# A change to a kernel

A Trainium2 kernel in raw Bass. Each change is traced through the code before it is run; then its result is given, and at the end why.

## The inputs

From the reference program:

~~~python
kernel_name = 'mk_cond_resid_d2_seqx_r2_2d6c65'
~~~

The reference program's inputs, by name, type and shape:

~~~text
x: float32 [16, 512, 512]
cond_1024: float32 [16, 512]
L0_cond_base_up: float32 [512, 512]
L0_cond_base_down: float32 [512, 512]
L0_cond_ln_gamma: float32 [512]
L0_cond_ln_beta: float32 [512]
L0_cond_W1: float32 [512, 512]
L0_cond_bias1: float32 [512]
L0_cond_W2: float32 [512, 16384]
L0_cond_bias2: float32 [16384]
L1_cond_Wx: float32 [512, 512]
L1_cond_Wh: float32 [512, 512]
L1_cond_b: float32 [512]
~~~

## The kernel

This version passes the check below.

~~~python
from contextlib import ExitStack
import concourse.bass as bass
from concourse import mybir
P = 128
F32 = mybir.dt.float32
F32R = mybir.dt.float32r
F16 = mybir.dt.float16
U32 = mybir.dt.uint32
ALU = mybir.AluOpType
ACT = mybir.ActivationFunctionType
AX = mybir.AxisListType
RANK = 8
LN_EPS = 1e-5
PARTS = 2
H_SCALE = 2.0 ** 15
W_TOP = 2.0 ** 14
W_LEAST = 2.0 ** -26
GROUPS = 2
REPS = 2
HI, LO = 0, 1
PASSES = ((HI, HI), (HI, LO), (LO, HI))
BULK_BANKS = 6
IDLE_MM = 3
BANK_U = 0
BANK_MID = (1, 2, 3, 1)
BANK_V = 0
BANK_OUT = (2, 3, 1, 2)
BANK_XW = (4, 5, 1, 3)
BANK_ROW = 4
BANK_UP = (4, 5, 2, 3)
BANK_IDLE = 0
SQ = 32
WARM_MM = 12
def portions(costs, shares):
    total, out, i, at = sum(costs), [], 0, 0.0
    for n in range(len(shares)):
        first, end = i, total * sum(shares[:n + 1]) / sum(shares)
        while i < len(costs) and at + costs[i] / 2 <= end:
            at += costs[i]
            i += 1
        out.append((first, i if n < len(shares) - 1 else len(costs)))
    return out
def first_items(kt):
    items = [(m, k, p) for m in range(kt - 1) for k in range(kt) for p in range(len(PASSES))]
    items += [(m, g, -1 - w) for m in range(kt - 1) for g in range(GROUPS) for w in (HI, LO)]
    items += [(kt - 1, k, p) for k in range(kt) for p in range(len(PASSES))]
    return items + [(kt - 1, g, -1 - w) for g in range(GROUPS) for w in (HI, LO)]
def dense_items(kt, rank):
    main = [[(m, k, p) for k in range(kt) for p in range(len(PASSES))] for m in range(kt)]
    low = [[(m, g, -1 - w) for g in range(GROUPS) for w in (HI, LO)] for m in range(kt)]
    if rank:
        items = main[0] + main[1] + low[0] + main[2][:6] + low[1] + main[2][6:] + low[2] + main[3] + low[3]
        return items
    else:
        items = main[0][:9] + main[1][:9] + main[0][9:] + main[1][9:]
    for m in range(2, kt):
        items += main[m]
    return items
FIRST_SLOT = -21
XT_AT = (-21, -17, -8, -7)
XHI_AT = (-20, -16, -7, -6)
XLO_AT = (-6, -5, -4, -3)
X1LO_SLOT = (18, 20, 22, 23)
U_SLOT = (-2, -2, -2, -1)
V_SLOT = (10, 10, 10, 11)
MID_SLOTS = (-1, (0.6,) + (1,) * 10)
OUT_SLOTS = (11, (0.6,) + (1,) * 10)
XW_SLOTS = (22, (1,) * 8)
Y_SLOT = (3, 4, 7, 9)
STREAM = 39
PE_FILL = {6: (0,), 7: (1,), 8: (2,), 9: (3,), 10: (4,), 11: (5,), 13: (-2,), 21: (6,), 22: (7,), 23: (8,), 27: (12,),
           28: (13,), 29: (10,), 30: (14,), 31: (15,), 32: (16,), 33: (17, 18), 34: (19,), 35: (20, 21), 36: (22,),
           37: (23,)}
ACT_FILL = {3: (-20, -16), 4: (-7, -6), 14: (-2,), 22: (6,), 23: (7,), 24: (8,), 30: (10,), 35: (19,), 36: (20,),
            37: (21,)}
DVE_FILL = {2: (-21, -17), 3: (-8, -7), 4: (-6, -5), 5: (-4, -3), 14: (-1,), 15: (0,), 16: (1,), 23: (7,), 25: (8,),
            26: (9,), 31: (11,), 32: (12,), 33: (13,), 34: (18,), 35: (19,), 36: (20,), 37: (21,), 38: (23,)}
FIRST_TAIL = 24
WH_HI_AT, WH_LO_AT, WX_HI_AT = 0, 1, 35
def build(nc: bass.Bass, x, cond, down, up, gamma, beta, w1, bias1, w2, bias2, wx, wh, b, y):
    B, T, D = x.shape
    KT = D // P
    TC = 512 // B
    NC = T // TC
    HT = KT // 2
    COLS = B * TC
    GB = B // GROUPS
    GC = GB * TC
    QUARTER = D * RANK
    W2C = P * RANK
    HALVES = 2 * 4 * KT
    assert COLS == 512 and GB * RANK * REPS == P and NC % 2 == 0 and KT == 4 and TC == 32
    with ExitStack() as ctx:
        def sb(name, shape, dt=F32):
            return ctx.enter_context(nc.sbuf_tensor(name, shape, dt))
        def psum(name, shape, dt=F32):
            return ctx.enter_context(nc.psum_tensor(name, shape, dt))
        def sem(name):
            return ctx.enter_context(nc.semaphore(name))
        down_s = sb("down_s", [P, 2, KT, D], F32R)
        up_s = sb("up_s", [P, 2, KT, D], F32R)
        wx_s = sb("wx_s", [P, 2, KT, D], F32R)
        wh_s = sb("wh_s", [P, PARTS, KT, D], F16)
        a2_s = sb("a2_s", [P, KT, GROUPS, P], F32R)
        b1_s = sb("b1_s", [P, KT, GROUPS, P], F32R)
        b2_s = sb("b2_s", [P, 2, GROUPS, D], F32R)
        a1_s = sb("a1_s", [P, 2, GROUPS, D], F32R)
        RING = 4
        work = sb("work", [P, RING + 2, KT * 512])
        xw = work[:, 2:4, :].rearrange("p s (k n) -> p s k n", k=KT)
        xn = work[:, 4, :].rearrange("p (b k q) -> p b k q", b=B, k=KT)
        yn = work[:, 2:4, :].rearrange("p s (b k q) -> p s b k q", b=B, k=KT)
        x1 = [work[:, s, :].rearrange("p (k n) -> p k n", k=KT) for s in (5, 0, 1)]
        up_f, down_f, wx_f = [work[:, s, :].rearrange("p (k n) -> p k n", k=KT) for s in range(3)]
        wh_f = work[:, RING + 1, :].rearrange("p (k n) -> p k n", k=KT)
        act_x = sb("act_x", [P, 2, KT, COLS], F32R)
        act_s = sb("act_s", [P, 2, KT, COLS], F32R)
        mid_s = sb("mid_s", [P, 2, KT, COLS], F32R)
        gel = sb("gel", [P, 2, COLS])
        both = sb("both", [P // 2, COLS])
        rank = sb("rank", [P // 2, COLS])
        rank_s = sb("rank_s", [P, COLS], F32R)
        mask = sb("mask", [P // 2, COLS], U32)
        mask_b = sb("mask_b", [P, 2, GB])
        mask_i = sb("mask_i", [P, GB], U32)
        ident = sb("ident", [P, P])
        z = sb("z", [P, KT, B])
        hf = sb("hf", [P, 4, KT, B])
        hs = sb("hs", [P, KT, PARTS, B], F16)
        seen = sb("seen", [P, 1])
        h0T = sb("h0T", [P, KT, B])
        z0s = sb("z0s", [P, KT, B])
        wmax = sb("wmax", [P, 3])
        top = sb("top", [1, 2])
        exp_bits = sb("exp_bits", [1, 1])
        top_i = sb("top_i", [1, 1], U32)
        sc1 = sb("sc1", [1, 3])
        ones = sb("ones", [1, P])
        scl = sb("scl", [P, 3])
        w_scale, fwd, inv = scl[:, 0:1], scl[:, 1:2], scl[:, 2:3]
        bs = sb("bs", [P, KT])
        w2_s = [(act_s, mid_s, wx_s)[n % 3] if n < 18 else (act_s, wx_s)[n % 2] for n in range(HALVES)]
        w2_prev = [max([m for m in range(n) if w2_s[m] is w2_s[n]], default=-1) for n in range(HALVES)]
        w1_f = work[:, RING, :].rearrange("p (k n) -> p k n", k=KT)
        wrow = sb("wrow", [2 * B, 2, W2C])
        cn = gel[0:B]
        vecs = hf[0:4 * KT].rearrange("p s k b -> p (s k b)")[:, 0:P]
        ln = sb("ln", [B, 8])
        cT = sb("cT", [P, KT, B])
        hT = sb("hT", [P, KT, B])
        h_s = sb("h_s", [P, KT, 2, B], F32R)
        fsum = sb("fsum", [P, RANK, B])
        vT = sb("vT", [P, 4, KT])
        bias2T = sb("bias2T", [P, 4, KT, RANK])
        fac = sb("fac", [P, 2, GROUPS, REPS, GB, RANK])
        rec = psum("rec", [P, 2, 512])
        R = [rec[:, f, 0:HT * (PARTS + 1) * B].rearrange("p (m j b) -> p m j b", m=HT, j=PARTS + 1) for f in range(2)]
        bulk = psum("bulk", [P, BULK_BANKS, 512])
        Z0 = rec[:, 1, 256:256 + KT * B].rearrange("p (k b) -> p k b", k=KT)
        cond_in = sem("cond_in")
        vec_in = sem("vec_in")
        vec_tr = sem("vec_tr")
        vT_done = sem("vT_done")
        small_in = sem("small_in")
        w1_in = sem("w1_in")
        ring_in = [sem(f"ring_in{i}") for i in range(RING)]
        wh_in = sem("wh_in")
        x_in = [sem(f"x_in{k}") for k in range(KT)]
        y_out = sem("y_out")
        pool_set = sem("pool_set")
        chain = sem("chain")
        ln_chain = sem("ln_chain")
        h0_tr = sem("h0_tr")
        h0T_done = sem("h0T_done")
        h0_mm = sem("h0_mm")
        sqrt_done = sem("sqrt_done")
        cond_tr = sem("cond_tr")
        cT_done = sem("cT_done")
        hT_mm = sem("hT_mm")
        hT_done = sem("hT_done")
        up_tr = sem("up_tr")
        up_split = sem("up_split")
        w_hi = sem("w_hi")
        w_split = sem("w_split")
        wmax_done = sem("wmax_done")
        wmax_tr = sem("wmax_tr")
        sc1_done = sem("sc1_done")
        scl_mm = sem("scl_mm")
        scl_done = sem("scl_done")
        wh_hi = sem("wh_hi")
        wh_split = sem("wh_split")
        fsum_done = sem("fsum_done")
        fac_hi = sem("fac_hi")
        up_hi = sem("up_hi")
        h_split = sem("h_split")
        w2_hi = sem("w2_hi")
        w2_lo = sem("w2_lo")
        row_hi = sem("row_hi")
        row_mm = sem("row_mm")
        row_done = sem("row_done")
        fac_mm = sem("fac_mm")
        fac_done = sem("fac_done")
        fac_tr = sem("fac_tr")
        fac_split = sem("fac_split")
        x_tr = sem("x_tr")
        u_mm = sem("u_mm")
        mid_mm = sem("mid_mm")
        v_mm = sem("v_mm")
        out_mm = sem("out_mm")
        xw_mm = sem("xw_mm")
        rec_mm = sem("rec_mm")
        y_done = sem("y_done")
        xhi_done = sem("xhi_done")
        xlo_done = sem("xlo_done")
        rank_low = sem("rank_low")
        rank_sum = sem("rank_sum")
        rank_sel = sem("rank_sel")
        rank_rnd = sem("rank_rnd")
        rank_done = sem("rank_done")
        gel_done = sem("gel_done")
        mid_done = sem("mid_done")
        x1_done = sem("x1_done")
        x1hi_done = sem("x1hi_done")
        x1lo_done = sem("x1lo_done")
        xw_done = sem("xw_done")
        z_done = sem("z_done")
        tanh_done = sem("tanh_done")
        hi_done = sem("hi_done")
        h_done = sem("h_done")
        xw_placed = sem("xw_placed")
        sum_done = sem("sum_done")
        w2_v = w2.rearrange("(k p) n -> p k n", p=P)
        W2_TILES = [(q, dt) for q in (2, 3, 1, 0) for dt in range(KT)]
        LAST = len(W2_TILES) - 1
        UP_ENTRY, DOWN_ENTRY, W2_ENTRY = 0, 1, 2
        WX_ENTRY = HALVES + 2
        def arrived(eng, e):
            eng.wait_ge(ring_in[e % RING], 16 * (e // RING + 1))
        def w2_raw(n):
            return work[:, (W2_ENTRY + n) % RING, :]
        def turned(n):
            return rec[:, n % 2, 512 - GROUPS * P:512]
        def turned_count(n):
            return (n % 8) - 3 if n < 8 else (n - 12) + 5
        def factor_views(n):
            q, dt = W2_TILES[n]
            if q in (1, 2):
                return (fac[:, n % 2, :, 0].rearrange("p g b r -> p g (b r)"),
                        (b1_s if q == 1 else a2_s)[:, dt].rearrange("p g (s n) -> p s g n", s=2))
            return (turned(n).rearrange("p (g n) -> p g n", g=GROUPS),
                    (a1_s if q == 0 else b2_s)[:, :, :, dt * P:(dt + 1) * P])
        def need(eng, s, n):
            if not isinstance(n, int) or n > 0:
                eng.wait_ge(s, n)
        def rows(a, c, k):
            return a[:, c * TC:(c + 1) * TC, k * P:(k + 1) * P].rearrange("b t (i q) -> i t b q", q=SQ)
        def move_y(eng, c, k, i):
            eng.dma_start(rows(y, c, k)[i], yn[i * SQ:(i + 1) * SQ, c % 2, :, k, :]).then_inc(y_out, 16)
        IN_OUT = 16 * KT * P // SQ
        block = ctx.enter_context(nc.Block())
        def stage_plan(items, by_slot):
            ends = {max(i for i, it in enumerate(items) if it[0] == m): m for m in range(KT)}
            starts = {min(i for i, it in enumerate(items) if it[0] == m): m for m in range(KT)}
            at = {m: next(r for r, part in by_slot.items() if i in part) for i, m in ends.items()}
            return items, by_slot, starts, ends, at
        def plan(rank, first, shares):
            items = dense_items(KT, rank)
            parts = portions([1 if p >= 0 else 0.5 for _, _, p in items], shares)
            return stage_plan(items, {first + n: range(*part) for n, part in enumerate(parts)})
        def cuts(first, at):
            return {first + n: range(a, e) for n, (a, e) in enumerate(zip((0,) + at, at))}
        STEADY = {"u": U_SLOT, "v": V_SLOT, "mid": plan(True, *MID_SLOTS), "out": plan(True, *OUT_SLOTS),
                  "xw": plan(False, *XW_SLOTS), "x1lo": X1LO_SLOT}
        FIRST = {"u": (-2,) * KT, "v": (10,) * KT,
                 "mid": stage_plan(first_items(KT), cuts(0, (6, 12, 18, 24, 30, 36, 44, 54, 64))),
                 "out": stage_plan(first_items(KT), cuts(12, (6, 12, 18, 24, 30, 36, 40, 44, 48, 54, 60, 64))),
                 "xw": plan(False, FIRST_TAIL, (1,) * 8), "x1lo": (19, 20, 21, FIRST_TAIL)}
        def sched(n):
            return STEADY if n else FIRST
        def tile_at(at, t):
            return [m for m in range(KT) if at[m] == t]
        def run_chunks(dense_slot, chunk):
            for r in range(FIRST_SLOT, FIRST_TAIL - TC):
                dense_slot(1, r)
            for t in range(FIRST_TAIL, TC):
                dense_slot(0, t)
                dense_slot(1, t - TC)
            for c in range(NC):
                chunk(c)
        @block.sync
        def _(sp):
            sp.dma_start(cn[:, 0, :], cond).then_inc(cond_in, 16)
            sp.dma_start(wh_f, wh.rearrange("(k p) n -> p k n", p=P)).then_inc(wh_in, 16)
            sp.dma_start(w1_f, w1.rearrange("(k p) n -> p k n", p=P)).then_inc(w1_in, 16)
            def load(e):
                if e - RING == UP_ENTRY:
                    sp.wait_ge(up_tr, KT)
                elif e - RING == DOWN_ENTRY:
                    sp.wait_ge(w_split, 1)
                elif e - RING >= W2_ENTRY:
                    sp.wait_ge(w2_lo, e - RING - W2_ENTRY + 1)
                if W2_ENTRY <= e < WX_ENTRY:
                    n = e - W2_ENTRY
                    q, dt = W2_TILES[n // 2]
                    c0 = q * QUARTER + dt * W2C + n % 2 * 512
                    src = w2_v[:, :, c0:c0 + 512]
                else:
                    w = {UP_ENTRY: up, DOWN_ENTRY: down, WX_ENTRY: wx}[e]
                    src = w.rearrange("(k p) n -> p k n", p=P)
                sp.dma_start(work[:, e % RING, :].rearrange("p (k n) -> p k n", k=KT),
                             src).then_inc(ring_in[e % RING], 16)
            def load_x(c, k):
                for i in range(P // SQ):
                    sp.dma_start(xn[i * SQ:(i + 1) * SQ, :, k, :], rows(x, c, k)[i]).then_inc(x_in[k], 16)
            for e in range(WX_ENTRY + 1):
                load(e)
                if e == RING + 1:
                    sp.wait_ge(hT_mm, 1)
                if RING < e <= RING + KT:
                    load_x(0, e - RING - 1)
            def next_x(c):
                for k in range(KT):
                    sp.wait_ge(x_tr, (c - 1) * KT + k + 1)
                    load_x(c, k)
            def store_y(c, quarters):
                for k in range(KT):
                    sp.wait_ge(y_done, c * KT + k + 1)
                    for i in quarters:
                        move_y(sp, c, k, i)
            for c in range(1, 4):
                next_x(c)
            for c in range(NC - 1):
                store_y(c, range(P // SQ))
                if c + 4 < NC:
                    next_x(c + 4)
            store_y(NC - 1, (0, 1))
            sp.wait_ge(y_out, IN_OUT * NC)
        @block.gpsimd
        def _(pool):
            nc.gpsimd.memset(ident[:], 0.0).then_inc(pool_set, 1)
            nc.gpsimd.memset(mask_b[:], 1.0).then_inc(pool_set, 1)
            pool.wait_ge(pool_set, 2)
            nc.gpsimd.affine_select(out=ident[:], in_=ident[:], compare_op=ALU.not_equal, fill=1.0, base=0,
                                    pattern=[[-1, P]], channel_multiplier=1).then_inc(pool_set, 1)
            for rep in range(REPS):
                m = mask_b[:, rep, :]
                base = -rep * GB * RANK
                nc.gpsimd.affine_select(out=m, in_=m, compare_op=ALU.is_ge, fill=0.0, base=base,
                                        pattern=[[-RANK, GB]], channel_multiplier=1).then_inc(pool_set, 1)
                pool.wait_ge(pool_set, 4 + 2 * rep)
                nc.gpsimd.affine_select(out=m, in_=m, compare_op=ALU.is_ge, fill=0.0, base=RANK - 1 - base,
                                        pattern=[[RANK, GB]], channel_multiplier=-1).then_inc(pool_set, 1)
            for n, (src, dst) in enumerate(((down_f, down_s), (wx_f, wx_s))):
                pool.wait_ge(w_hi, n + 1)
                nc.gpsimd.tensor_tensor(dst[:, LO], src, dst[:, HI].bitcast(F32), ALU.subtract).then_inc(w_split, 1)
            for c in range(NC):
                pool.wait_ge(x1lo_done, (c + 1) * KT)
                for t in range(TC):
                    pool.wait_ge(h_done, 2 * (c * TC + t) + 2)
                    xs = x1[c % 3].rearrange("p k (b t) -> p k b t", t=TC)[:, :, :, t]
                    nc.gpsimd.tensor_tensor(xs, xs, hf[:, t % 4], ALU.add).then_inc(sum_done, 1)
        @block.scalar
        def _(act):
            for v, vec in enumerate((gamma, beta, bias1, b)):
                act.dma_start(vecs[v * KT:(v + 1) * KT, :], vec.rearrange("(k p) -> k p", p=P)).then_inc(vec_in, 16)
            act.wait_ge(ln_chain, 5)
            nc.scalar.activation(ln[:, 4:5], ln[:, 3:4], ACT.Sqrt).then_inc(sqrt_done, 1)
            nc.scalar.activation(seen[0:B], ln[:, 3:4], ACT.Gelu)
            for q in range(4):
                act.dma_start(bias2T[:, q], bias2[q * QUARTER:(q + 1) * QUARTER].rearrange(
                    "(k p r) -> p k r", p=P, r=RANK)).then_inc(small_in, 16)
            def w2_high(n):
                arrived(act, W2_ENTRY + n)
                if w2_prev[n] >= 0:
                    act.wait_ge(row_hi, w2_prev[n] + 1)
                    act.wait_ge(w2_lo, w2_prev[n] + 1)
                nc.scalar.copy(w2_s[n][:, HI].rearrange("p k n -> p (k n)"), w2_raw(n)).then_inc(w2_hi, 1)
            act.wait_ge(hT_mm, 1)
            act.wait_ge(vT_done, 1)
            for m in range(KT):
                h1 = bulk[:, 1, m * B:(m + 1) * B]
                nc.scalar.activation(hT[:, m, :], h1, ACT.Gelu, bias=vT[:, 2, m:m + 1])
                last = nc.scalar.activation(h_s[:, m, HI, :], h1, ACT.Gelu, bias=vT[:, 2, m:m + 1])
            last.then_inc(hT_done, 1)
            def up_high(k):
                act.wait_ge(up_tr, k + 1)
                nc.scalar.copy(up_s[:, HI, k], bulk[:, BANK_UP[k], :]).then_inc(up_hi, 1)
            arrived(act, DOWN_ENTRY)
            nc.scalar.copy(down_s[:, HI], down_f).then_inc(w_hi, 1)
            up_high(0)
            up_high(1)
            w2_high(0)
            up_high(2)
            up_high(3)
            w2_high(1)
            def factor_high(n):
                act.wait_ge(fac_done, n + 1)
                src, dst = factor_views(n)
                if W2_TILES[n][0] in (0, 3):
                    act.wait_ge(fac_tr, turned_count(n))
                nc.scalar.copy(dst[:, HI], src).then_inc(fac_hi, 1)
            def row_copy(n):
                act.wait_ge(row_mm, n + 1)
                if n >= 4:
                    act.wait_ge(fac_mm, n // 2 - 1)
                nc.scalar.copy(wrow[:, n // 2 % 2, n % 2 * 512:n % 2 * 512 + 512],
                               bulk[0:2 * B, BANK_ROW + n % 2, :]).then_inc(row_done, 1)
            def place(n, f):
                c, t = n // TC, n % TC
                if t == 0:
                    act.wait_ge(xw_done, (c + 1) * KT)
                nc.scalar.activation(R[f][:, :, PARTS, :],
                                     xw[:, c % 2].rearrange("p k (b t) -> p k b t", t=TC)[:, f * HT:(f + 1) * HT, :, t],
                                     ACT.Copy).then_inc(xw_placed, 1)
            def dense_slot(n, r):
                for k in tile_at(XHI_AT, r):
                    act.wait_ge(x_tr, n * KT + k + 1)
                    if k == 0:
                        need(act, mid_mm, n * KT)
                    nc.scalar.copy(act_x[:, HI, k], x1[n % 3][:, k]).then_inc(xhi_done, 1)
                for e, last_slot, mm, bank in ((0, sched(n)["u"][-1], u_mm, BANK_U), (1, sched(n)["v"][-1], v_mm, BANK_V)):
                    if r == last_slot:
                        act.wait_ge(mm, n + 1)
                        need(act, rank_sel, 2 * n + e)
                        nc.scalar.copy(both[:], bulk[P // 2:P, bank, :]).then_inc(rank_low, 1)
                for m in tile_at(sched(n)["mid"][-1], r):
                    act.wait_ge(mid_mm, n * KT + m + 1)
                    need(act, mid_done, n * KT + m - 1)
                    if m == 0:
                        need(act, out_mm, n * KT)
                    nc.scalar.activation(gel[:, m % 2], bulk[:, BANK_MID[m], :], ACT.Gelu)
                    nc.scalar.activation(mid_s[:, HI, m], bulk[:, BANK_MID[m], :], ACT.Gelu).then_inc(gel_done, 1)
                for m in tile_at(sched(n)["out"][-1], r - 1):
                    act.wait_ge(x1_done, n * KT + m + 1)
                    if m == 0:
                        need(act, xw_mm, n * KT)
                    nc.scalar.copy(act_s[:, HI, m], x1[n % 3][:, m]).then_inc(x1hi_done, 1)
                for m in tile_at(sched(n)["xw"][-1], r):
                    act.wait_ge(xw_mm, n * KT + m + 1)
                    if m == 0:
                        need(act, y_out, IN_OUT * (n - 1))
                    nc.scalar.activation(xw[:, n % 2, m], bulk[:, BANK_XW[m], :], ACT.Identity,
                                         bias=bs[:, m:m + 1], scale=fwd).then_inc(xw_done, 1)
            for i in range(STREAM):
                if i + 2 < HALVES:
                    w2_high(i + 2)
                if i % 2 and 0 <= i // 2 - 2 <= LAST:
                    factor_high(i // 2 - 2)
                if i < HALVES:
                    row_copy(i)
                for r in ACT_FILL.get(i, ()):
                    dense_slot(0, r)
                if i == WH_HI_AT:
                    act.wait_ge(scl_done, 1)
                    nc.scalar.activation(wh_s[:, 0], wh_f, ACT.Identity, scale=w_scale).then_inc(wh_hi, 1)
                if i == WX_HI_AT:
                    arrived(act, WX_ENTRY)
                    nc.scalar.copy(wx_s[:, HI], wx_f).then_inc(w_hi, 1)
            def chunk(c):
                for t in range(TC):
                    n = c * TC + t
                    for f in range(2):
                        half = slice(f * HT, (f + 1) * HT)
                        act.wait_ge(z_done, 2 * n + f + 1)
                        if f == 0 and n >= 4:
                            act.wait_ge(sum_done, n - 3)
                        nc.scalar.activation(hf[:, t % 4, half], z[:, half], ACT.Tanh, scale=inv).then_inc(tanh_done, 1)
                    for f in range(2) if n + 1 < T else ():
                        place(n + 1, f)
                    if c + 1 < NC:
                        dense_slot(c + 1, t)
                    if c + 2 < NC:
                        dense_slot(c + 2, t - TC)
            run_chunks(dense_slot, chunk)
            for k in range(KT):
                act.wait_ge(y_done, (NC - 1) * KT + k + 1)
                for i in (2, 3):
                    move_y(act, NC - 1, k, i)
        @block.vector
        def _(dve):
            links = {chain: 0, ln_chain: 0}
            def link(ins, s=chain):
                links[s] += 1
                ins.then_inc(s, 1)
                dve.wait_ge(s, links[s])
            nc.vector.memset(ones[:], 1.0)
            nc.vector.memset(sc1[:], 0.0)
            link(nc.vector.memset(exp_bits[:], float("inf")))
            nc.vector.memset(rank[:], 0.0)
            dve.wait_ge(cond_in, 16)
            link(nc.vector.tensor_reduce(ln[:, 0:1], cn[:, 0, :], AX.X, ALU.add), ln_chain)
            link(nc.vector.tensor_scalar(ln[:, 1:2], ln[:, 0:1], 1.0 / D, None, ALU.mult), ln_chain)
            link(nc.vector.tensor_scalar(cn[:, 1, :], cn[:, 0, :], ln[:, 1:2], None, ALU.subtract), ln_chain)
            link(nc.vector.tensor_tensor_reduce(out=both[0:B, :], in0=cn[:, 1, :], in1=cn[:, 1, :], scale=1.0,
                                                scalar=0.0, op0=ALU.mult, op1=ALU.add, accum_out=ln[:, 2:3]), ln_chain)
            link(nc.vector.tensor_scalar(ln[:, 3:4], ln[:, 2:3], 1.0 / D, LN_EPS, ALU.mult, ALU.add), ln_chain)
            dve.wait_ge(h0_tr, 1)
            nc.vector.tensor_copy(h0T[:], bulk[:, 0, KT * B:2 * KT * B].rearrange(
                "p (k b) -> p k b", k=KT)).then_inc(h0T_done, 1)
            dve.wait_ge(sqrt_done, 1)
            link(nc.vector.reciprocal(ln[:, 5:6], ln[:, 4:5]), ln_chain)
            link(nc.vector.tensor_scalar(ln[:, 6:7], ln[:, 5:6], ln[:, 5:6], ln[:, 3:4], ALU.mult, ALU.mult), ln_chain)
            link(nc.vector.tensor_scalar(ln[:, 7:8], ln[:, 6:7], -0.5, 1.5, ALU.mult, ALU.add), ln_chain)
            link(nc.vector.tensor_scalar(ln[:, 6:7], ln[:, 7:8], ln[:, 5:6], None, ALU.mult), ln_chain)
            link(nc.vector.tensor_scalar(cn[:, 1, :], cn[:, 1, :], ln[:, 6:7], None, ALU.mult), ln_chain)
            dve.wait_ge(vec_tr, 1)
            nc.vector.tensor_copy(vT[:], bulk[:, 2, 0:4 * KT].rearrange("p (v k) -> p v k", v=4)).then_inc(vT_done, 1)
            dve.wait_ge(cond_tr, 1)
            dve.wait_ge(vT_done, 1)
            for k in range(KT):
                last = nc.vector.tensor_scalar(cT[:, k, :], bulk[:, 0, k * B:(k + 1) * B], vT[:, 0, k:k + 1],
                                               vT[:, 1, k:k + 1], ALU.mult, ALU.add)
            last.then_inc(cT_done, 1)
            dve.wait_ge(wh_in, 16)
            w_rows = wh_f.rearrange("p k n -> p (k n)")
            link(nc.vector.tensor_reduce(wmax[:, 0:1], w_rows, AX.X, ALU.max))
            link(nc.vector.tensor_reduce(wmax[:, 1:2], w_rows, AX.X, ALU.min))
            nc.vector.scalar_tensor_tensor(out=wmax[:, 2:3], in0=wmax[:, 1:2], scalar=-1.0, in1=wmax[:, 0:1],
                                           op0=ALU.mult, op1=ALU.max).then_inc(wmax_done, 1)
            dve.wait_ge(h0_mm, 1)
            link(nc.vector.tensor_copy(z0s[:], Z0))
            dve.wait_ge(hT_done, 1)
            nc.vector.tensor_tensor(h_s[:, :, LO, :], hT[:], h_s[:, :, HI, :].bitcast(F32),
                                    ALU.subtract).then_inc(h_split, 1)
            dve.wait_ge(wmax_tr, 1)
            link(nc.vector.tensor_reduce(top[:, 0:1], rec[0:1, 0, 0:P], AX.X, ALU.max))
            link(nc.vector.tensor_scalar(top[:, 1:2], top[:, 0:1], W_LEAST, None, ALU.max))
            link(nc.vector.tensor_tensor(top_i[:], top[:, 1:2].bitcast(U32), exp_bits[:].bitcast(U32),
                                         ALU.bitwise_and))
            link(nc.vector.tensor_scalar(sc1[:, 2:3], top_i[:].bitcast(F32), 1 / (W_TOP * H_SCALE), None, ALU.mult))
            link(nc.vector.reciprocal(sc1[:, 1:2], sc1[:, 2:3]))
            nc.vector.tensor_scalar(sc1[:, 0:1], sc1[:, 1:2], 1 / H_SCALE, None, ALU.mult).then_inc(sc1_done, 1)
            dve.wait_ge(pool_set, 7)
            link(nc.vector.tensor_tensor(mask_i[:], mask_b[:, 0, :], mask_b[:, 1, :], ALU.add))
            mv = mask[:].rearrange("p (g b t) -> p g b t", g=GROUPS, t=TC)
            for g in range(GROUPS):
                nc.vector.tensor_copy(mv[:, g], mask_i[0:P // 2, :].rearrange("p (b o) -> p b o", o=1)
                                      .broadcast_to([P // 2, GB, TC]))
            dve.wait_ge(scl_mm, 1)
            link(nc.vector.tensor_copy(scl[:], rec[:, 1, 0:3]))
            nc.vector.tensor_scalar(z0s[:], z0s[:], fwd, None, ALU.mult)
            nc.vector.tensor_scalar(bs[:], vT[:, 3, :], fwd, None, ALU.mult).then_inc(scl_done, 1)
            def w2_low(n):
                dve.wait_ge(w2_hi, n + 1)
                if w2_prev[n] >= 0:
                    dve.wait_ge(row_mm, w2_prev[n] + 1)
                dst = w2_s[n].rearrange("p s k n -> p s (k n)")
                nc.vector.tensor_tensor(dst[:, LO], w2_raw(n), dst[:, HI].bitcast(F32),
                                        ALU.subtract).then_inc(w2_lo, 1)
            def split_up(k):
                src = bulk[:, BANK_UP[k], :]
                dve.wait_ge(up_hi, k + 1)
                nc.vector.tensor_tensor(up_s[:, LO, k], src, up_s[:, HI, k].bitcast(F32),
                                        ALU.subtract).then_inc(up_split, 1)
            def factor(n):
                q, dt = W2_TILES[n]
                f = fac[:, n % 2]
                dve.wait_ge(fac_mm, n + 1)
                if n == 0:
                    dve.wait_ge(small_in, 64)
                if n >= 2:
                    dve.wait_ge(fac_split, n - 1)
                nc.vector.tensor_reduce(fsum[:], rec[:, n % 2, 0:RANK * 2 * B].rearrange(
                    "p (r s b) -> p r b s", r=RANK, s=2), AX.X, ALU.add).then_inc(fsum_done, 1)
                dve.wait_ge(fsum_done, n + 1)
                pw = fsum[:].rearrange("p r (g b) -> p g b r", g=GROUPS)
                bias = bias2T[:, q, dt:dt + 1, :].rearrange("p (o a) r -> p o a r", o=1).broadcast_to([P, GROUPS, GB, RANK])
                for rep in range(REPS):
                    last = nc.vector.tensor_tensor(f[:, :, rep], pw, bias, ALU.add)
                last.then_inc(fac_done, 1)
            def split_factor(n):
                src, dst = factor_views(n)
                dve.wait_ge(fac_hi, n + 1)
                nc.vector.tensor_tensor(dst[:, LO], src, dst[:, HI].bitcast(F32), ALU.subtract).then_inc(fac_split, 1)
            def turn_x(n, k):
                if n == 0:
                    dve.wait_ge(wh_split, 1)
                dve.wait_ge(x_in[k], IN_OUT // KT * (n + 1))
                nc.vector.transpose(x1[n % 3][:, k].rearrange("p (b t) -> p b t", t=TC), xn[:, :, k, :]).then_inc(x_tr, 1)
            def dense_slot(n, r):
                for k in tile_at(XT_AT, r):
                    turn_x(n, k)
                for k in tile_at(XLO_AT, r):
                    dve.wait_ge(xhi_done, n * KT + k + 1)
                    nc.vector.tensor_tensor(act_x[:, LO, k], x1[n % 3][:, k], act_x[:, HI, k].bitcast(F32),
                                            ALU.subtract).then_inc(xlo_done, 1)
                for e, last_slot, bank in ((0, sched(n)["u"][-1], BANK_U), (1, sched(n)["v"][-1], BANK_V)):
                    if r == last_slot + 1:
                        dve.wait_ge(rank_low, 2 * n + e + 1)
                        nc.vector.tensor_tensor(both[:], both[:], bulk[0:P // 2, bank, :], ALU.add).then_inc(rank_sum, 1)
                    if r == last_slot + 2:
                        dve.wait_ge(rank_sum, 2 * n + e + 1)
                        nc.vector.copy_predicated(rank[:], mask[:], both[:]).then_inc(rank_sel, 1)
                        dve.wait_ge(rank_sel, 2 * n + e + 1)
                        if e == 0:
                            need(dve, out_mm, n * KT)
                        else:
                            dve.wait_ge(mid_mm, (n + 1) * KT)
                        nc.vector.tensor_copy(rank_s[0:P // 2, :], rank[:]).then_inc(rank_rnd, 1)
                    if r == last_slot + 3:
                        dve.wait_ge(rank_rnd, 2 * n + e + 1)
                        nc.vector.tensor_tensor(rank_s[P // 2:P, :], rank[:], rank_s[0:P // 2, :].bitcast(F32),
                                                ALU.subtract).then_inc(rank_done, 1)
                for m in tile_at(sched(n)["mid"][-1], r - 1):
                    dve.wait_ge(gel_done, n * KT + m + 1)
                    nc.vector.tensor_tensor(mid_s[:, LO, m], gel[:, m % 2], mid_s[:, HI, m].bitcast(F32),
                                            ALU.subtract).then_inc(mid_done, 1)
                for m in tile_at(sched(n)["out"][-1], r):
                    dve.wait_ge(out_mm, n * KT + m + 1)
                    nc.vector.scalar_tensor_tensor(out=x1[n % 3][:, m], in0=x1[n % 3][:, m], scalar=2.0,
                                                   in1=bulk[:, BANK_OUT[m], :], op0=ALU.mult,
                                                   op1=ALU.add).then_inc(x1_done, 1)
                for m in tile_at(sched(n)["x1lo"], r):
                    dve.wait_ge(x1hi_done, n * KT + m + 1)
                    nc.vector.tensor_tensor(act_s[:, LO, m], x1[n % 3][:, m], act_s[:, HI, m].bitcast(F32),
                                            ALU.subtract).then_inc(x1lo_done, 1)
            def turn_y(c, k):
                if k == 0:
                    dve.wait_ge(sum_done, TC * (c + 1))
                    dve.wait_ge(xw_placed, 2 * (TC * (c + 1) - 1))
                nc.vector.transpose(yn[:, c % 2, :, k, :], x1[c % 3][:, k].rearrange(
                    "p (b t) -> p b t", t=TC)).then_inc(y_done, 1)
            for k in range(KT):
                split_up(k)
            for i in range(STREAM):
                if i < HALVES:
                    w2_low(i)
                if i % 2 == 0 and 0 <= i // 2 - 3 <= LAST:
                    split_factor(i // 2 - 3)
                if i % 2 == 0 and 0 <= i // 2 - 2 <= LAST:
                    factor(i // 2 - 2)
                if i == WH_LO_AT:
                    dve.wait_ge(wh_hi, 1)
                    nc.vector.scalar_tensor_tensor(out=wh_s[:, 1], in0=wh_f, scalar=w_scale, in1=wh_s[:, 0],
                                                   op0=ALU.mult, op1=ALU.subtract).then_inc(wh_split, 1)
                for r in DVE_FILL.get(i, ()):
                    dense_slot(0, r)
            def chunk(c):
                for t in range(TC):
                    n = c * TC + t
                    for f in range(2):
                        half = slice(f * HT, (f + 1) * HT)
                        if n == 0:
                            dve.wait_ge(xw_done, KT)
                            nc.vector.tensor_tensor(z[:, half], z0s[:, half], xw[:, 0].rearrange(
                                "p k (b t) -> p k b t", t=TC)[:, half, :, 0], ALU.add).then_inc(z_done, 1)
                            continue
                        dve.wait_ge(rec_mm, 2 * (n - 1) + f + 1)
                        nc.vector.tensor_reduce(z[:, half], R[f].rearrange("p m j b -> p m b j"),
                                                AX.X, ALU.add).then_inc(z_done, 1)
                    for f in range(2):
                        half = slice(f * HT, (f + 1) * HT)
                        dve.wait_ge(tanh_done, 2 * n + f + 1)
                        nc.vector.tensor_scalar(hs[:, half, 0, :], hf[:, t % 4, half], H_SCALE, None,
                                                ALU.mult).then_inc(hi_done, 1)
                        dve.wait_ge(hi_done, 2 * n + f + 1)
                        nc.vector.scalar_tensor_tensor(out=hs[:, half, 1, :], in0=hf[:, t % 4, half],
                                                       scalar=H_SCALE, in1=hs[:, half, 0, :], op0=ALU.mult,
                                                       op1=ALU.subtract).then_inc(h_done, 1)
                    for k in tile_at(Y_SLOT, t) if c >= 1 else ():
                        turn_y(c - 1, k)
                    if c + 1 < NC:
                        dense_slot(c + 1, t)
                    if c + 2 < NC:
                        dense_slot(c + 2, t - TC)
            run_chunks(dense_slot, chunk)
            for k in range(KT):
                turn_y(NC - 1, k)
        @block.tensor
        def _(pe):
            pe.wait_ge(pool_set, 3)
            for _ in range(WARM_MM):
                nc.tensor.transpose(bulk[:, 5, 0:P], ident[:], ident[:])
            pe.wait_ge(cond_in, 16)
            for k in range(KT):
                last = nc.tensor.transpose(bulk[:, 0, (KT + k) * B:(KT + k + 1) * B], cn[:, 0, k * P:(k + 1) * P],
                                           ident[0:B, 0:B])
            last.then_inc(h0_tr, 1)
            pe.wait_ge(vec_in, 64)
            nc.tensor.transpose(bulk[:, 2, 0:4 * KT], vecs, ident[0:4 * KT, 0:4 * KT]).then_inc(vec_tr, 1)
            def first_state(m):
                for k in range(KT):
                    last = nc.tensor.matmul(Z0[:, m, :], wh_f[:, k, m * P:(m + 1) * P], h0T[:, k, :],
                                            start=(k == 0), stop=(k == KT - 1))
                return last
            pe.wait_ge(wh_in, 16)
            pe.wait_ge(h0T_done, 1)
            first_state(0)
            first_state(1)
            pe.wait_ge(ln_chain, 10)
            for k in range(KT):
                last = nc.tensor.transpose(bulk[:, 0, k * B:(k + 1) * B], cn[:, 1, k * P:(k + 1) * P], ident[0:B, 0:B])
            last.then_inc(cond_tr, 1)
            first_state(2)
            first_state(3).then_inc(h0_mm, 1)
            pe.wait_ge(cT_done, 1)
            pe.wait_ge(w1_in, 16)
            for m in range(KT):
                for k in range(KT):
                    last = nc.tensor.matmul(bulk[:, 1, m * B:(m + 1) * B], w1_f[:, k, m * P:(m + 1) * P], cT[:, k, :],
                                            start=(k == 0), stop=(k == KT - 1))
            last.then_inc(hT_mm, 1)
            pe.wait_ge(wmax_done, 1)
            nc.tensor.transpose(rec[0:1, 0, 0:P], wmax[:, 2:3], ident[:]).then_inc(wmax_tr, 1)
            arrived(pe, UP_ENTRY)
            for k in range(KT):
                for n in range(KT):
                    last = nc.tensor.transpose(bulk[:, BANK_UP[k], n * P:(n + 1) * P],
                                               up_f[:, n, k * P:(k + 1) * P], ident[:])
                last.then_inc(up_tr, 1)
            pe.wait_ge(sc1_done, 1)
            nc.tensor.matmul(rec[:, 1, 0:3], ones[:], sc1[:], start=True, stop=True).then_inc(scl_mm, 1)
            def turn(n):
                pe.wait_ge(fac_done, n + 1)
                for g in range(GROUPS):
                    last = nc.tensor.transpose(turned(n)[:, g * P:(g + 1) * P],
                                               fac[:, n % 2, g].rearrange("p e b r -> p (e b r)"), ident[:])
                last.then_inc(fac_tr, 1)
            def spread(n):
                pe.wait_ge(row_done, 2 * n + 2)
                if n >= 2:
                    pe.wait_ge(fac_split, n - 1)
                wv = wrow[:, n % 2, :].rearrange("b (d r) -> b d r", r=RANK)
                for r in range(RANK):
                    last = nc.tensor.transpose(rec[:, n % 2, r * 2 * B:(r + 1) * 2 * B], wv[:, :, r],
                                               ident[0:2 * B, 0:2 * B])
                last.then_inc(fac_mm, 1)
            def row(n):
                for part, ready, done in ((HI, w2_hi, row_hi), (LO, w2_lo, row_mm)):
                    pe.wait_ge(ready, n + 1)
                    if part == HI and n < 2:
                        pe.wait_ge(up_split, n + 1)
                    elif part == HI:
                        pe.wait_ge(row_done, n - 1)
                    for k in range(KT):
                        last = nc.tensor.matmul(bulk[0:2 * B, BANK_ROW + n % 2, :], h_s[:, k].rearrange("p s b -> p (s b)"),
                                                w2_s[n][:, part, k, :], start=(part == HI and k == 0),
                                                stop=(part == LO and k == KT - 1))
                    last.then_inc(done, 1)
            def rank_in(out_bank, fac_s, src, k):
                for g in range(GROUPS):
                    for a in (HI, LO):
                        last = nc.tensor.matmul(bulk[:, out_bank, g * GC:(g + 1) * GC], fac_s[:, k, g, :],
                                                src[:, a, k, g * GC:(g + 1) * GC], start=(k == g == a == 0),
                                                stop=(k == KT - 1 and a == LO), skip_group_check=True)
                return last
            def dense(stage_plan, i, banks, w_s, src, rank_f, done):
                items, _, starts, ends, _ = stage_plan
                m, k, p = items[i]
                if p >= 0:
                    a, w = PASSES[p]
                    mm = nc.tensor.matmul(bulk[:, banks[m], :], w_s[:, w, k, m * P:(m + 1) * P], src[:, a, k, :],
                                          start=(i in starts), stop=(i in ends), skip_group_check=True)
                else:
                    mm = nc.tensor.matmul(bulk[:, banks[m], k * GC:(k + 1) * GC],
                                          rank_f[:, -1 - p, k, m * P:(m + 1) * P], rank_s[:, k * GC:(k + 1) * GC],
                                          start=False, stop=(i in ends), skip_group_check=True)
                if i in ends:
                    mm.then_inc(done, 1)
            def quadrant(fo, fi):
                for m in range(HT):
                    for k in range(fi * HT, (fi + 1) * HT):
                        n = fo * HT + m
                        for q in range(PARTS):
                            last = nc.tensor.matmul(R[fo][:, m, 0:PARTS, :], wh_s[:, q, k, n * P:(n + 1) * P],
                                                    hs[:, k, :, :], start=(m == k == q == 0),
                                                    stop=(k == KT - 1 and q == PARTS - 1), skip_group_check=True)
                return last
            def dense_slot(n, r):
                mid, out, xw_plan = sched(n)["mid"], sched(n)["out"], sched(n)["xw"]
                for k in tile_at(sched(n)["u"], r):
                    pe.wait_ge(xlo_done, n * KT + k + 1)
                    if n == 0:
                        pe.wait_ge(fac_split, k + 1)
                    last = rank_in(BANK_U, a2_s, act_x, k)
                    if k == KT - 1:
                        last.then_inc(u_mm, 1)
                for i in mid[1].get(r, ()):
                    m, k, p = mid[0][i]
                    if i == 0 and n == 0:
                        pe.wait_ge(w_split, 1)
                    if i in mid[2] and m in (0, 2):
                        need(pe, xw_done, (n - 1) * KT + 3 + m // 2)
                    if i in mid[2] and m == KT - 1:
                        pe.wait_ge(gel_done, n * KT + 1)
                    if n == 0 and m == 0 and p == 0:
                        pe.wait_ge(xlo_done, k + 1)
                    if p == -1 and m == k == 0:
                        pe.wait_ge(rank_done, 2 * n + 1)
                    if n == 0 and p == -1 and k == 0:
                        pe.wait_ge(fac_split, KT + m + 1)
                    dense(mid, i, BANK_MID, down_s, act_x, b2_s, mid_mm)
                for k in tile_at(sched(n)["v"], r):
                    pe.wait_ge(mid_done, n * KT + k + 1)
                    if n == 0:
                        pe.wait_ge(fac_split, 2 * KT + k + 1)
                    last = rank_in(BANK_V, b1_s, mid_s, k)
                    if k == KT - 1:
                        last.then_inc(v_mm, 1)
                for i in out[1].get(r, ()):
                    m, k, p = out[0][i]
                    if i == 0:
                        pe.wait_ge(mid_done, n * KT + KT)
                    if i in out[2] and m == KT - 1:
                        pe.wait_ge(x1_done, n * KT + 1)
                    if p == -1 and m == k == 0:
                        pe.wait_ge(rank_done, 2 * n + 2)
                    if n == 0 and p == -1 and k == 0:
                        pe.wait_ge(fac_split, 3 * KT + m + 1)
                    dense(out, i, BANK_OUT, up_s, mid_s, a1_s, out_mm)
                for i in xw_plan[1].get(r, ()):
                    m, k, p = xw_plan[0][i]
                    if i == 0 and n == 0:
                        pe.wait_ge(w_split, 2)
                    if i in xw_plan[2] and m < 2:
                        need(pe, xw_done, (n - 1) * KT + m + 1)
                    if p == 0 and m == 0:
                        pe.wait_ge(x1lo_done, n * KT + k + 1)
                    dense(xw_plan, i, BANK_XW, wx_s, act_s, None, xw_mm)
            pe.wait_ge(h_split, 1)
            for i in range(STREAM):
                if i < HALVES:
                    row(i)
                if i % 2 and 0 <= i // 2 - 1 <= LAST:
                    spread(i // 2 - 1)
                if i % 2 == 0 and 0 <= i // 2 - 2 <= LAST and W2_TILES[i // 2 - 2][0] in (0, 3):
                    turn(i // 2 - 2)
                for r in PE_FILL.get(i, ()):
                    dense_slot(0, r)
            def chunk(c):
                if c == 0:
                    pe.wait_ge(wh_split, 1)
                for t in range(TC):
                    n = c * TC + t
                    if n > 0:
                        pe.wait_ge(h_done, 2 * n - 1)
                        pe.wait_ge(xw_placed, 2 * (n - 1) + 1)
                        quadrant(0, 0)
                        pe.wait_ge(xw_placed, 2 * (n - 1) + 2)
                        quadrant(1, 0)
                        pe.wait_ge(h_done, 2 * n)
                        quadrant(0, 1).then_inc(rec_mm, 1)
                        quadrant(1, 1).then_inc(rec_mm, 1)
                    if c + 1 < NC:
                        dense_slot(c + 1, t)
                    if c + 2 < NC:
                        dense_slot(c + 2, t - TC)
                    for k in range(IDLE_MM) if c == NC - 1 else ():
                        nc.tensor.matmul(bulk[:, BANK_IDLE, :], down_s[:, HI, 0, 0:P], act_s[:, HI, k % KT, :],
                                         start=True, stop=True)
            run_chunks(dense_slot, chunk)
_INS = ["x", "cond_1024", "L0_cond_base_down", "L0_cond_base_up", "L0_cond_ln_gamma", "L0_cond_ln_beta", "L0_cond_W1",
        "L0_cond_bias1", "L0_cond_W2", "L0_cond_bias2", "L1_cond_Wx", "L1_cond_Wh", "L1_cond_b"]
def kernel(**inputs):
    import numpy as _np
    import concourse.bacc as _bacc
    from concourse import mybir as _mybir
    from concourse.bass_utils import run_bass_kernel_spmd as _run
    nc = _bacc.Bacc("TRN2", target_bir_lowering=False, num_devices=1)
    arrays, args = {}, []
    for name in _INS:
        a = _np.ascontiguousarray(inputs[name])
        arrays[f"in_{name}_dram"] = a
        args.append(nc.dram_tensor(f"in_{name}_dram", a.shape, _mybir.dt.from_np(a.dtype), kind="ExternalInput").ap())
    out = nc.dram_tensor("out_0_dram", inputs["x"].shape, _mybir.dt.float32, kind="ExternalOutput").ap()
    build(nc, *args, out)
    r = _run(nc, [arrays], core_ids=[0])
    return r.results[0]["out_0_dram"]
~~~

## The check

Each version is built for the chip and then run in the instruction-level simulator with its race detector on. The run must end, and the outputs must be finite and agree with the reference within bounds. A version can fail by a data race, a semaphore race, a deadlock, NaN or inf, wrong values, a read of memory that it has not written, or a refusal by the build. The simulator fills memory that was never written with NaN and refuses most reads of bytes that still belong to an earlier tile. The race detector takes semaphore waits and drains, with what follows from them, as order. Queue order serves between TensorE's matmuls and transposes, except in the row-tile case below; on another engine it does not order a compute instruction's write after an earlier compute instruction's read, whatever the distance. It also counts as data races, when nothing orders them, two engines on one PSUM bank and 32-partition quadrant, reads included; two matmuls from different row tiles of one tiling mode into one bank and quadrant; and two Pool instructions in which different Q7 cores both read or both write the same 16 partitions, the cores being counted from each operand's start partition. A wait on an engine's compute instruction covers its earlier compute instructions. Most reads of SBUF or PSUM bytes last written under another tensor's name are refused, padding included.

## Change 1, to the kernel above

~~~diff
--- before.py
+++ after.py
@@ -818,6 +818,13 @@
                         pe.wait_ge(x1lo_done, n * KT + k + 1)
                     dense(xw_plan, i, BANK_XW, wx_s, act_s, None, xw_mm)
             pe.wait_ge(h_split, 1)
+            arrived(pe, W2_ENTRY)
+            pe.wait_ge(up_split, KT)
+            for k in range(2):
+                for j in range(4):
+                    nc.tensor.matmul(bulk[32 * j:32 * j + 2 * B, BANK_XW[3], 0:256], hT[:, k:k + 2, :].rearrange("p k b -> p (k b)"),
+                                     work[:, W2_ENTRY % RING, k * 1024:(k + 1) * 1024].rearrange("p (m s) -> p m s", s=4)[:, :, j],
+                                     start=(k == 0), stop=(k == 1), skip_group_check=True)
             for i in range(STREAM):
                 if i < HALVES:
                     row(i)
~~~

### Trace

1. The diff has one hunk, on TensorE between `pe.wait_ge(h_split, 1)` and the stream loop.
   - `arrived(pe, W2_ENTRY)` adds a wait on `ring_in[2]`.
   - `pe.wait_ge(up_split, KT)` adds a wait for 4.
   - Eight matmuls read `hT` and ring slot 2 of `work`, and write columns 0:256 of bulk bank `BANK_XW[3]` = 3 in four partition groups.

2. Shapes. TC = 512 // B = 32 gives B = 16, so 2*B = 32. `hT[:, k:k+2, :]` is [128, 32] for k = 0 and k = 1, inside KT = 4. The moving view takes 1024 columns, split into 256 groups of 4, and picks index j: [128, 256] with step 4. For k = 1 it covers columns 1024 to 2047 of a 2048-wide slot. The output is partitions 32j to 32j+31, 256 fp32 = 1 KiB, inside one bank. Both operands are F32 and contract over 128 partitions. Starts 0/32/64/96 are the column tiles that the Trainium skill's TensorE page allows. No shape fault appears.

3. Accumulation. For each j, k = 0 has `start=True` and k = 1 has `start=False`. Could start at j = 1 clear j = 0's bits? The PSUM page of the Trainium skill puts the clear at bank times written quadrants, and each j has its own quadrant, so the groups stay apart. All use the full 128 rows, so there is no row-tile pair.

4. Bank 3, earlier users. `BANK_UP[3]` = 3 is read by ACT in `up_high(3)` and by DVE in `split_up(3)`. `split_up(3)` waits `up_hi` 4 and its increment brings `up_split` to 4. The new wait for 4 therefore covers both readers. Later, `BANK_MID[2]` = 3 opens with `start=(i in starts)` over all 512 columns on the same engine, so the leftover result is overwritten.

5. Is `hT` written before it is read? ACT's gelu writes precede `hT_done`. DVE waits `hT_done` before incrementing `h_split`, and PE waits `h_split`. This is closed.

6. Can the added waits deadlock? `up_split` 4 needs `up_hi` 4. ACT runs `up_high(0)`, `up_high(1)`, `w2_high(0)`, `up_high(2)`, `up_high(3)`. `w2_high(0)` needs entry 2, and load(2) has no wait because e - RING = -2. `w2_prev[0]` is -1, so no row is needed. `up_tr` comes from PE earlier in its own stream, as does `scl_mm`. All counts are reachable without the stream loop.

7. Is slot 2 filled before the read? `arrived` waits `ring_in[2]` >= 16 * (2 // 4 + 1) = 16, the full count of load(2). The read after the write is ordered.

8. Is slot 2 held until the new matmuls finish? Its next load is e = 6, since 6 % 4 = 2. The guard is `elif e - RING >= W2_ENTRY: sp.wait_ge(w2_lo, e - RING - W2_ENTRY + 1)`, with value 6 - 4 - 2 + 1 = 1. The first `w2_lo` increment is DVE's `w2_low(0)`. That waits `w2_hi` >= 1 and, with `w2_prev[0]` = -1, no `row_mm`. DVE before it runs only the four `split_up` calls, fed by ACT.

9. Could another SP wait supply the PE edge? load(4) waits `up_tr` 4, which PE raises before the new code. load(5) waits `w_split` 1, raised by Pool after ACT's `w_hi`. Then `hT_mm` 1 is also earlier on PE. load_x(0, 0) adds nothing. So load(6) depends on no PE instruction after `h_split`. The original kernel needed none, because PE read only the split copies in `w2_s`, never raw `work` at this point.

10. Follow it through. PE passes `up_split` 4 and streams eight matmuls from slot 2. DVE meanwhile does `w2_low(0)`, raises `w2_lo` to 1, and SP issues load(6) into the same 2048 columns. Nothing orders those DMA writes after PE's reads. This is a write after read without an edge, whatever the actual timing.

11. A related point: load(6) also raises `ring_in[2]` to 32 without an edge from PE's wait for 16. Entry 2 has fully arrived before load(6) can issue, since ACT waited for it, so the threshold is met by the right DMA. This is a lesser concern than the unordered bytes. Other slots are untouched: the hunk reads only slot 2.

12. Weighing: banks, shapes, progress and initialisation close. The missing order between the matmuls' reads of `work[:, 2]` and load(6)'s write is present on every schedule, and values need not change because the result in bank 3 is discarded. The forecast is a data race in SBUF, with the semaphore reading of step 11 as a less likely first report.

Verdict before the run: it fails with a data race (chance of passing: 4 in 100).

### Result

The version failed with a data race.

~~~text
RaceCondition: Single-core race (core 0)
WRITE(work) without proper synchronization with prior op READ(work) which is PE instruction #72, but this WRITE is only synchronized with PE instructions through #71. The current op is SDMA packets on HWDGE queue of SP (qSPDynamicHW) engines 0,1,2,3,4,5,6,7,8,9,10,11,12,13,14,15 (#13 on engine 0).
Prior Instruction I-14072 :  PE Matmult wait:S[up_split]>=4 out=[dt.float32@bulk_set+1536:[[3072, 32], [1, 256]]] in=[dt.float32@work_set+4096:[[12288, 128], [4, 256]], dt.float32@hT_set:[[64, 128], [1, 32]]] start_tensor_calc=True stop_tensor_calc=False tile_size=(128, 32) tile_position=(0, 0) 
Current Instruction I-69 :  SP DMACopy wait:S[w2_lo]>=1 out=[dt.float32@work_set+4096:[[12288, 128], [512, 4], [1, 512]]] in=[dt.float32@in_L0_cond_W2_dram_set+10240:[[16384, 128], [2097152, 4], [1, 512]]] queue=qSPDynamicHW mode=Copy oob_is_err=True cce_op=AluOpType.bypass single_packet=False ant_dge_precooked=True  update:S[ring_in2]+=16
  Fi
~~~

## Trying a fix

Steps 8 to 10 found this: PE #72 (I-14072) reads `work_set+4096`, slot 2, while I-69, `load(6)`, waits only for `w2_lo` 1. The repair must supply a PE edge; `row_hi` 1 from `row(0)` follows all eight matmuls and already exists.

~~~diff
--- before.py
+++ after.py
@@ -300,4 +300,6 @@
                 elif e - RING >= W2_ENTRY:
                     sp.wait_ge(w2_lo, e - RING - W2_ENTRY + 1)
+                    if e - RING == W2_ENTRY:
+                        sp.wait_ge(row_hi, 1)
                 if W2_ENTRY <= e < WX_ENTRY:
                     n = e - W2_ENTRY
~~~

`row_hi` reaches 1 after the first half of `row(0)`, which stands behind the new reads on PE, so both the bytes and the `ring_in[2]` increment of `load(6)` come after them. `row(0)` needs entry 2, `h_split` and the up splits, none of which needs `load(6)`, so no cycle is seen. Later `row_hi` increments follow the counted one on PE. The remaining risk is an objection to the column-tiled matmuls that the first fault hid, which seems small. Chance of passing: 93 in 100.

The patched version passed the check.

The run confirms that waiting for `row_hi` 1 before `load(6)` removes the reported race and exposes no further fault in the simulator; the patched version was not run on a chip. It cures the fault and keeps all eight matmuls. The load gives up its overlap with them and also waits for the four HI matmuls of `row(0)`, slightly more order than a semaphore on the last added matmul would give. The hunk reads no other slot.

## Why change 1 failed

A ring slot may be reloaded when every reader of the old bytes is ordered before the load; the rule comes from the check's treatment of DMA and TensorE as unordered without a wait. In the first kernel, the raw slot's readers, ScalarE's copy and VectorE's subtraction, stand before `w2_lo`, so that one semaphore was enough.

The Trainium skill makes engines independent apart from semaphores, so on a chip the DMA could overwrite operands mid-read. The products in bank 3 are overwritten later by a start matmul over the whole bank, so the shown lines put no wrong value in the output.

The trace in hindsight. The forecast was right, and steps 8 to 10 decided it. Step 9's search for another SP wait is borne out by the run. Step 11's lesser concern is no fault: `load(6)` is issued after `w2_lo`, which follows `w2_hi` and so ScalarE's own wait for the full 16 on `ring_in[2]`. Its increments are thus ordered after those that TensorE's wait counts, which is enough even without an edge from that wait. The patched version adds that edge as well. One sentence of step 8 is too narrow: before `w2_low(0)` VectorE runs its whole setup as well as the four `split_up` calls, with waits on TensorE such as `h0_tr`, `wmax_tr` and `scl_mm`. TensorE raises all of these before the new code, so the conclusion stands.

To carry over. When a change adds a reader of a ring slot, check that the waits ahead of the slot's next load, taken together, depend on that reader finishing, not merely on the earlier readers.
